# A change to a kernel

A Trainium2 kernel in raw Bass. Each change is traced through the code before it is run; then its result is given, and at the end why.

## The inputs

From the reference program:

~~~python
kernel_name = 'mk_gps_d1_gnn_r8_09e7db'
~~~

The reference program's inputs, by name, type and shape:

~~~text
x: float32 [6250, 512]
src: int32 [100000]
dst: int32 [100000]
L0_gnn_W_src: float32 [512, 512]
L0_gnn_b_src: float32 [512]
L0_gnn_W_dst: float32 [512, 512]
L0_gnn_b_dst: float32 [512]
L0_gnn_W_val: float32 [512, 512]
L0_gnn_b_val: float32 [512]
L0_gnn_attn_l: float32 [8, 64]
L0_gnn_attn_r: float32 [8, 64]
L0_mix_Wq: float32 [512, 512]
L0_mix_Wk: float32 [512, 512]
L0_mix_Wv: float32 [512, 512]
L0_mix_Wo: float32 [512, 512]
L0_mix_omega_q: float32 [64, 64]
L0_mix_omega_k: float32 [64, 64]
L0_ffn_gate_w: float32 [1, 512, 8]
L0_ffn_experts: float32 [8, 512, 512]
~~~

## The kernel

This version passes the check below. Parts that the changes do not touch are left out, as marked.

~~~python
import concourse.bass as bass
from concourse import mybir
from contextlib import ExitStack
FP32 = mybir.dt.float32
INT32 = mybir.dt.int32
BF16 = mybir.dt.bfloat16
ALU = mybir.AluOpType
ACT = mybir.ActivationFunctionType
AX = mybir.AxisListType
N, D = 6250, 512
E = 100000
H, F = 8, 64
P = 125
T = N // P
ET = E // P
KC = D // 128
GT = 2 * P
G = N // GT
C = H // 2
NCH = 16
CL = E // NCH
CT = CL // P
X = 8
# ... lines 24 to 31 left out
LAG = 5
NXI = 6
LOGLAG = 2
# ... lines 35 to 42 stand in the diff
EPS_PHI = 1e-8
FCLAMP = 50.0
FAR = -1.0e30
BITS = 30
SINK = 8
SCALE = F ** -0.5
class Steps:
    def __init__(self, eng, sem, passed=None):
        self.passed = passed
        self.eng, self.sem, self.base, self.n, self.i, self.per = eng, sem, 0, 0, 0, 0
# ... lines 53 to 58 left out
        self.base, self.n, self.i, self.per = self.base + trips * self.per, 0, 0, 0
    def done(self, ins, apart=False):
        self.n += 1
        ins.then_inc(self.sem, 1)
        self.eng.wait_ge(self.sem, self.i * self.per + self.base + self.n)
        if apart:
            self.eng.sem_inc(self.passed, 1)
# ... lines 66 to 69 left out
def staggered(eng, stages, steps=None, per=0):
# ... lines 71 to 89 left out
def gps_layer(nc, x, srcT, dstT, dst, W_src, b_src, W_dst, b_dst, W_val, b_val, attn_l, attn_r,
              Wq, Wk, Wv, Wo, omega_q, omega_k, gate_w, experts, out):
    ctx = ExitStack()
    with ctx:
        def sb(name, shape, dt=FP32):
            return ctx.enter_context(nc.sbuf_tensor(name, shape, dt))
        def sem(name):
            return ctx.enter_context(nc.semaphore(name))
        def dram(name, shape):
            return nc.dram_tensor(name, shape, FP32, kind="Internal").ap()
        el_tab = dram("el_tab", (N, H))
        er_tab = dram("er_tab", (N, H))
# ... lines 102 to 108 stand in the diff
        R2 = sb("R2", [128, 16384])
        xnT_all = R1[:, 0:KC * N].rearrange("p (k n) -> p k n", k=KC)
        scan_d = R1[:, 0:CL]
        scan_e = R1[:, CL:2 * CL]
        scan_m = R1[:, 2 * CL:3 * CL]
# ... lines 114 to 119 stand in the diff
        w_o = WS[0]
        ring = R2[0:P, 6400:6400 + RING * D].rearrange("p (s n) -> p s n", s=RING)
# ... lines 122 to 128 stand in the diff
        s_wsrc = R2[:, 6400:8448].rearrange("p (k n) -> p k n", k=KC)
        s_wdst = R2[:, 8448:10496].rearrange("p (k n) -> p k n", k=KC)
        s_prod = R2[:, 10496:12544].rearrange("p (k n) -> p k n", k=KC)
        s_al = R2[:, 12544:13056]
        s_ar = R2[:, 13056:13568]
        s_bs = R2[:, 13568:14080]
# ... lines 135 to 138 left out
        elr_all = negdst[:, :].rearrange("p (a t h) -> p a t h", a=2, h=H)
        ident = sb("ident", [128, 128])
        ones = sb("ones", [128, 128])
        halves = sb("halves", [128, 128])
        before = sb("before", [128, 128])
# ... lines 144 to 160 left out
        x_in = [wk(1024 * b, 1024).rearrange("p (j n) -> p j n", j=2) for b in range(NXI)]
        ln_st6 = [wk(6144 + 12 * b, 12).rearrange("p (j n) -> p j n", j=2) for b in range(2)]
        ln_mv = [wk(6168 + 4 * b, 4).rearrange("p (j n) -> p j n", j=2) for b in range(2)]
        ln_std = [wk(6176 + 2 * b, 2) for b in range(2)]
# ... lines 165 to 175 left out
        vout = R2[0:P, 14592:15616].rearrange("p (j n) -> p j n", j=2)
# ... lines 177 to 179 left out
        xm = wk(0, 1024).rearrange("p (j n) -> p j n", j=2)
# ... lines 181 to 199 left out
                                                  for a_ in (5100, 2600, 2200, 3000, 3400, 4000, 4400, 5500)]
        gT, hits = wk(5900, 4 * P), wk(3000, 4 * P)
        found, trial, miss, trialw = wk(4800, 1), wk(4802, 1), wk(4804, 1), wk(4810, P)
# ... lines 203 to 209 stand in the diff
        smi = sb("smi", [P, 4, X], INT32)
        xsn = [work[0:SLOT, D * s:D * (s + 1)] for s in range(2)]
        xsT = [work[:, 1024 + 448 * s:1472 + 448 * s] for s in range(2)]
        xs = [R1[0:SLOT, XW * q:XW * (q + 1)] for q in range(NX)]
        xs_tok = [a_.bitcast(INT32)[:, D + 3:D + 4] for a_ in xs]
        ys = [R1[0:SLOT, XW * NX + D * q:XW * NX + D * (q + 1)] for q in range(NX)]
        ps = ctx.enter_context(nc.psum_tensor("ps", [128, 8, 512], FP32))
        def two(b, rows=128):
            return ps[0:rows, b:b + 2, 0:500]
        def chunk(b, k, lo, n, rows=128):
            return ps[0:rows, b + k // 2, (k % 2) * GT + lo:(k % 2) * GT + lo + n]
        names = """elr_params omega_params xn_ready xnT_ready elr_ready idx_loaded val_params proj_params consts_ready
# ... lines 222 to 234 stand in the diff
        xT_loaded = [sem(f"xT_loaded{b}") for b in range(2)]
        val_written = [sem(f"val_written{j}") for j in range(2)]
        xm_in = [sem(f"xm_in{j}") for j in range(2)]
        xm_out = [sem(f"xm_out{j}") for j in range(2)]
# ... lines 239 to 244 stand in the diff
        @block.sync
        def _(sp_):
            eng = sp_
            wv4 = "(k p) n -> p k n"
# ... lines 249 to 257 stand in the diff
            for g in range(NXI):
                load_x(g)
            with nc.allow_non_contiguous_dma(reason="32-byte rows"):
                for g in range(G):
                    if g + NXI < G:
                        load_x(g + NXI)
                    if g >= LOGLAG + 1:
                        store_el(g - LOGLAG - 1)
                    if g == 10:
                        eng.wait_ge(S["consts_ready"], 2)
                        eng.dma_start(er_starts.rearrange("(p a r) h -> p a (r h)", p=P, a=16),
                                      blank[:, 0:400].unsqueeze(1).to_broadcast([P, 16, 400])).then_inc(S["er_zeroed"], 16)
                        eng.wait_ge(S["welr_ready"], 1)
                        eng.dma_start(w_k, Wk.rearrange(wv4, p=128)).then_inc(S["proj_params"], 16)
                    if g == 13:
                        eng.dma_start(w_vg, W_val.rearrange(wv4, p=128)).then_inc(S["val_params"], 16)
                        eng.dma_start(bval[:, :], b_val.partition_broadcast(P)).then_inc(S["val_params"], 16)
                        for o_, m_ in ((omk, omega_k), (omq, omega_q)):
                            for r in range(2):
                                eng.dma_start(o_[F * r:F * r + F, F * r:F * r + F], m_).then_inc(S["omega_params"], 16)
                    if g == 16:
                        for w_, m_ in ((w_v, Wv), (w_q, Wq)):
# ... lines 280 to 285 stand in the diff
                    eng.wait_ge(S["v_psum"], used)
                eng.dma_start(xT[b], xnT_all[:, :, bass.ds(g * GT, GT)]).then_inc(xT_loaded[b], 16)
# ... lines 288 to 294 stand in the diff
            def trip(i):
                load_xT(2 * i + 1, 1, 4 * i)
                store_val(2 * i, 0)
# ... lines 298 to 300 left out
                store_val(2 * i + 1, 1)
                zero_xs(4 * i + 2)
                zero_xs(4 * i + 3)
            trip(0)
            eng.wait_ge(S["er_ready"], 1)
            with nc.allow_non_contiguous_dma(reason="32-byte rows"):
                eng.dma_start(er_v, elr_all[:, 1, :, :]).then_inc(S["er_tab_written"], 16)
            with eng.Fori(1, G // 2) as i:
                trip(i)
            store_val(G - 1, 0)
            for t in range(T - 2, T):
                zero_xs(t)
            eng.dma_start(xs_tab[N:ROWS, :], blank[0:ROWS - N, :]).then_inc(S["zero_written"], 16)
            eng.wait_ge(S["lq_psum"], G)
            eng.dma_start(w_o, Wo.rearrange(wv4, p=128)).then_inc(S["wo_loaded"], 16)
            for j in range(2):
                eng.wait_ge(val_written[j], 16 * G)
            eng.wait_ge(S["er_started"], 16 * T)
            eng.wait_ge(S["chunk_er"], 16)
            eng.dma_start(er_starts[0:NCH, :], sm[0:NCH, 0, :]).then_inc(S["heads_written"], 16)
            eng.wait_ge(S["heads_written"], 16)
            eng.dma_start(R2[0:P, 8448:8448 + ET * H], er_starts.rearrange("(p r) h -> p (r h)", p=P)).then_inc(S["ert_loaded"], 16)
# ... lines 323 to 332 stand in the diff
            eng.wait_ge(S["wo_psum"], 2 * G)
            eng.wait_ge(S["attn_ready"], G)
            for c in range(NCH):
                eng.dma_start(scan_m[H * c:H * c + H, :].bitcast(INT32), dst[c * CL:(c + 1) * CL].partition_broadcast(H)).then_inc(S["dst_loaded"], 16)
# ... lines 337 to 343 left out
            def hold(sem_, value):
                eng.wait_ge(sem_, value)
                eng.sem_inc(S["sp_passed"], 1)
            def load_xm(t):
                hold(S["xm_back"], 16 * t)
                eng.dma_start(xmb[0:P, bass.ds(t % 4, 1), :].rearrange("p a n -> p (a n)"), rows(xm_tab, t)).then_inc(S["xm_back"], 16)
            def store_x1(t):
                hold(S["x1_ready"], t + 1)
                hold(S["x1_kept"], 16 * t)
                eng.dma_start(rows(out, t), acc[:, bass.ds(t, 1), 0:D].rearrange("p a n -> p (a n)")).then_inc(S["x1_kept"], 16)
# ... lines 354 to 368 left out
            def trip(i):
                for m in range(2 * XT):
                    n, q, r = 2 * XT * i + m, m % NX, 2 * i + m // NX
                    eng.wait_ge(out_written[q], 16 * r)
                    eng.dma_start(xs[q], xs_tab[bass.ds(n * SLOT, SLOT), :]).then_inc(xs_loaded[q], 16)
            trips(eng, X // 2, trip)
            for q in range(NX):
                eng.wait_ge(out_written[q], 16 * X)
        @block.gpsimd
# ... lines 378 to 385 stand in the diff
            eng.sem_inc(S["consts_ready"], 1)
            for t_ in (ident, halves, half2, before):
                st.done(eng.memset(t_[:, :], 0.0))
            for t_ in (kvb, kob, kvacc):
# ... lines 390 to 396 stand in the diff
                                      pattern=[[-1, 128]], channel_multiplier=1))
            for r in range(2):
# ... lines 399 to 429 stand in the diff
                                       in_=elr_all[:, 1, t, :], in_offset=None,
                                       bounds_check=E - 1, oob_is_err=False).then_inc(S["er_started"], 16)
            gather_logits(ERAT, ET)
            eng.wait_ge(S["xm_ready"], 2 * G)
            eng.wait_ge(S["wo_psum"], 2 * G)
            st.done(eng.iota(iota_f[0:P, :], pattern=[[1, P]], base=0, channel_multiplier=0, allow_small_or_imprecise_dtypes=True))
# ... lines 436 to 440 left out
            eng.sem_inc(S["iota_ready"], 1)
            for j in range(2):
                eng.wait_ge(val_written[j], 16 * G)
            def gather_pair(u):
                for s in range(2):
                    eng.indirect_dma_start(out=ring[:, (2 * u + s) % RING, :], out_offset=None, in_=val_tab[:, :],
                                           in_offset=bass.IndirectOffsetOnAxis(ap=src_i[:, 2 * u + s:2 * u + s + 1], axis=0))\
                        .then_inc(gathered[u % PAIRS], 16)
            def report(u):
                eng.wait_ge(gathered[u % PAIRS], 32 * (u // PAIRS + 1))
                eng.sem_inc(S["vals_ready"], 2)
# ... lines 452 to 467 left out
            for n in range(X * XT):
                q = n % NX
                eng.wait_ge(S["y_ready"], n + 1)
                eng.indirect_dma_start(out=out[:, :], out_offset=bass.IndirectOffsetOnAxis(ap=xs_tok[q], axis=0),
                                       in_=ys[q], in_offset=None,
                                       bounds_check=N - 1, oob_is_err=False).then_inc(out_written[q], 16)
        @block.tensor
        def _(pe):
            pe.sem_inc(S["tile_free"], RING)
            pe.sem_inc(S["onehot_free"], 2)
# ... lines 478 to 483 stand in the diff
                    pe.wait_ge(S["xnT_ready"], g - 1)
                for j in range(2):
                    pe.wait_ge(S["xn_ready"], 2 * g + j + 1)
                    for k in range(KC):
                        last = pe.transpose(chunk(2 * (s % 2), k, j * P, P), x_in[s][0:P, j, 128 * k:128 * k + 128], ident[0:P, 0:P])
                last.then_inc(S["xn_transposed"], 1)
            def logits(g, s):
                pe.wait_ge(S["xnT_ready"], g + 1)
                if not isinstance(g, int) or g >= 2:
                    pe.wait_ge(S["lt_copied"], g - 1)
                if isinstance(g, int) and g == 0:
                    pe.wait_ge(S["welr_ready"], 1)
                for k in range(KC):
                    last = mm(ps[0:2 * H, 4 + s, 0:GT], welr[:, k, :], xnT_all[:, k, bass.ds(g * GT, GT)], k == 0, k == KC - 1)
                last.then_inc(S["lt_psum"], 1)
            def turn_back(g, s):
# ... lines 500 to 505 stand in the diff
                last.then_inc(S["elr_psum"], 1)
            def trip(i):
                for b in range(NXI):
                    g = NXI * i + b
                    turn(g, b)
                    if not isinstance(g, int) or g >= 1:
# ... lines 512 to 528 left out
            def group(g, b, u):
# ... lines 530 to 536 left out
                def values(j):
                    pe.wait_ge(S["vg_read"], 2 * g + j)
# ... lines 539 to 544 left out
                    last.then_inc(S["v_psum"], 1)
# ... lines 546 to 630 left out
            def block_sums(c):
                lo = pe.value_load(hi_tab[0:1, bass.ds(c, 1)], min_val=0, max_val=ET // 2 - 1)
                hi = pe.value_load(hi_tab[0:1, bass.ds(c + 1, 1)], min_val=0, max_val=ET // 2 - 1)
# ... lines 634 to 666 left out
            def trip(i):
                pe.wait_ge(S["col_ready"], i + 1)
                mm(ps[0:P, 0, 0:X], ones[0:P, 0:P], sm[:, 0, :]).then_inc(S["col_psum"], 1)
            trips(pe, SINK, trip)
            pe.wait_ge(S["gA_ready"], 1)
            for k in range(4):
                n = min(128, T * X - 128 * k)
                last = pe.transpose(ps[0:n, 1, P * k:P * k + P], gA[:, 128 * k:128 * k + n], ident[0:P, 0:P])
            last.then_inc(S["gT_psum"], 1)
# ... lines 676 to 684 stand in the diff
                mm(ps[0:P, 2, 0:T * X], before[0:P, 0:P], win)
                mm(ps[0:P, 3, 0:T * X], ones[0:P, 0:P], win).then_inc(S["pre_psum"], 1)
            pe.wait_ge(S["experts_loaded"], 16 * X)
            def turn_xs(n, s):
                pe.wait_ge(S["xs_normed"], n + 1)
                pe.wait_ge(S["xsT_copied"], max(n - 1, 0) if isinstance(n, int) else n - 1)
# ... lines 691 to 693 left out
            def product(n, s, e_):
                pe.wait_ge(S["xsT_copied"], n + 1)
                pe.wait_ge(S["y_ready"], max(n - 1, 0) if isinstance(n, int) else n - 1)
# ... lines 697 to 699 left out
                last.then_inc(S["y_psum"], 1)
# ... lines 701 to 709 left out
            trip(X // 2 - 1, True)
        @block.scalar
        def _(act):
# ... lines 713 to 719 stand in the diff
                           (s_bs, b_src), (s_bd, b_dst)):
                act.dma_start(d_, a_.partition_broadcast(128)).then_inc(S["elr_params"], 16)
            act.dma_start(src_i[:, :], srcT).then_inc(S["idx_loaded"], 16)
            act.dma_start(dst_i[:, :], dstT).then_inc(S["idx_loaded"], 16)
            with nc.allow_non_contiguous_dma(reason="small"):
                act.dma_start(gw[:, :, :], gate_w.rearrange("o (k p) e -> p (o k) e", p=128)).then_inc(S["omega_params"], 16)
                act.dma_start(smi[0:NCH, 0, 0:1], dst.rearrange("(c r) -> c r", c=NCH)[:, 0:1]).then_inc(S["heads_loaded"], 16)
            act.wait_ge(S["consts_ready"], 2)
            def deviation(g, s):
                act.wait_ge(S["ln_var"], g + 1)
                fn(ln_std[s][0:P, :], ln_mv[s][0:P, :, 1], ACT.Sqrt, bias=eps[0:P, :]).then_inc(S["ln_std"], 1)
            def copy_xT(g, s):
                act.wait_ge(S["xn_transposed"], g + 1)
                fn(xnT_all[:, :, bass.ds(g * GT, GT)].rearrange("p (b q) n -> p b q n", q=2),
                   two(2 * s).rearrange("p b (q n) -> p b q n", q=2), ACT.Copy).then_inc(S["xnT_ready"], 1)
            def copy_lt(g, s):
                act.wait_ge(S["lt_psum"], g + 1)
                if not isinstance(g, int) or g >= 2:
                    act.wait_ge(S["elr_psum"], g - 1)
                fn(lt_sb[s], ps[0:2 * H, 4 + s, 0:GT], ACT.Copy).then_inc(S["lt_copied"], 1)
            def copy_logits(g, s):
                act.wait_ge(S["elr_psum"], g + 1)
# ... lines 742 to 762 left out
            def group(g):
# ... lines 764 to 767 left out
                def v_copy(j):
                    act.wait_ge(S["v_psum"], 2 * g + j + 1)
# ... lines 770 to 815 left out
            def block_onehots(c):
                lo = act.value_load(hi_tab[0:1, bass.ds(c, 1)], min_val=0, max_val=ET // 2 - 1)
                hi = act.value_load(hi_tab[0:1, bass.ds(c + 1, 1)], min_val=0, max_val=ET // 2 - 1)
# ... lines 819 to 823 left out
                fn(iota_f[0:P, :], iota_f[0:P, :], ACT.Identity, bias=one125[0:P, :]).then_inc(S["act_step"], 1)
                act.wait_ge(S["act_step"], 2 * (hi + c) + 2 + c + 1)
# ... lines 826 to 828 left out
            def copy_sums(c, hi):
                act.wait_ge(S["onehot_free"], 2 * (hi + c) + 2 + 2)
# ... lines 831 to 835 left out
            def deviation2(t):
                act.wait_ge(S["var_ready"], t + 1)
                fn(stds[0:P, bass.ds(t % 2, 1)], acc[:, bass.ds(t, 1), D + 1:D + 2].rearrange("p a n -> p (a n)"), ACT.Sqrt, bias=eps[0:P, :])\
                    .then_inc(S["std_ready"], 1)
# ... lines 840 to 844 left out
            def trip(i):
                for s in range(2):
                    n = 2 * i + s
                    act.wait_ge(S["xs_transposed"], n + 1)
                    act.wait_ge(S["y_psum"], max(n - 1, 0) if isinstance(n, int) else n - 1)
                    fn(xsT[s], ps[:, 4 + s, 0:KC * SLOT], ACT.Copy).then_inc(S["xsT_copied"], 1)
            trips(act, X * XT // 2, trip)
        @block.vector
# ... lines 853 to 890 stand in the diff
                st.done(v.tensor_scalar(slot_s[:, :], start, float(E), None, ALU.add))
                v.sem_inc(S["row_ready"], 1)
            def stats(g, b, u):
                v.wait_ge(x_loaded[b % NXI], 16 * (u + 1))
                for j in range(2):
                    st.done(v.bn_stats(out=ln_st6[b % 2][0:P, j, :], in_=x_in[b % NXI][0:P, j, :]), apart=True)
                    last = v.bn_aggr(out=ln_mv[b % 2][0:P, j, :], in_=ln_st6[b % 2][0:P, j, :])
                last.then_inc(S["ln_var"], 1)
            def norm(g, b):
                s_ = b % 2
                v.wait_ge(S["ln_std"], g + 1)
# ... lines 902 to 906 left out
            def fold_logit_weights():
# ... lines 908 to 915 left out
                v.sem_inc(S["welr_ready"], 1)
            def add_bias():
                v.wait_ge(S["elr_ready"], G)
                er_ = elr_all[:, 1, :, :]
                v.tensor_tensor(out=er_, in0=er_, in1=belr[:, 0:H].unsqueeze(1).to_broadcast([P, T, H]), op=ALU.add).then_inc(S["er_ready"], 1)
            def trip(i):
                if not isinstance(i, int):
                    st.loop(i, 3 * NXI)
                for b in range(NXI):
                    g = NXI * i + b
                    stats(g + 1, b + 1, i + (b + 1) // NXI)
# ... lines 927 to 944 stand in the diff
            v.wait_ge(S["val_params"], 32)
            v.wait_ge(S["consts_ready"], 2)
            def trip(g):
                st.loop(g, 3)
                def values(j):
                    v.wait_ge(S["vg_psum"], 2 * g + j + 1)
                    v.wait_ge(val_written[j], 16 * g)
                    v.tensor_tensor(out=vout[:, j, :], in0=ps[0:P, 2, :], in1=bval[:, :], op=ALU.add).then_inc(S["vg_read"], 1)
# ... lines 953 to 958 left out
                for j in range(2):
                    v.wait_ge(S["kexp_done"], 4 * g + 2 * j + 2)
# ... lines 961 to 970 left out
                v.wait_ge(S["lq_psum"], g + 1)
                v.tensor_scalar(ts2, two(2), EPS_PHI * EPS_PHI, None, ALU.max).then_inc(S["lq_read"], 1)
                v.wait_ge(S["qexp_done"], 2 * g + 2)
                st.done(v.tensor_scalar(ts2, ts2, EPS_PHI, None, ALU.max))
                v.tensor_tensor(out=xnT_all[:, :, bass.ds(g * GT, GT)], in0=ts3, in1=ts23, op=ALU.mult).then_inc(S["phiq_ready"], 1)
# ... lines 976 to 981 left out
            for r in range(2):
                h_ = slice(F * r, F * r + F)
                for c in range(C):
                    v.tensor_copy(kob[h_, c, h_], kv4[h_, c, 128:129].to_broadcast([F, F])).then_inc(S["dve_misc"], 1)
                v.tensor_copy(kvb[h_, :, h_], kv4[h_, :, h_]).then_inc(S["kvb_ready"], 4)
            v.wait_ge(S["dve_misc"], 2 * C)
            def divide(g):
                v.wait_ge(S["qkv_psum"], g + 1)
                st.done(v.reciprocal(rq.rearrange("p (b n) -> p b n", b=2), two(2)))
                v.wait_ge(S["wo_psum"], 2 * g)
                v.tensor_tensor(out=attnT.rearrange("p (b n) -> p b n", b=2), in0=two(0), in1=rq.rearrange("p (b n) -> p b n", b=2), op=ALU.mult)\
                    .then_inc(S["attn_ready"], 1)
            def add_x(g):
                for j in range(2):
                    v.wait_ge(S["wo_psum"], 2 * g + j + 1)
                    v.wait_ge(xm_in[j], 16 * (g + 1))
                    v.tensor_tensor(out=xm[0:P, j, :], in0=xm[0:P, j, :], in1=ps[0:P, 4 + j, :], op=ALU.add).then_inc(S["xm_ready"], 1)
# ... lines 999 to 1006 left out
            st.done(v.tensor_reduce(out=same[:, 0:X], in_=ident[:, :].rearrange("q (a b) -> q b a", b=X), axis=AX.X, op=ALU.add))
            for a_ in (8, 16, 32, 64):
                st.done(v.tensor_copy(same[:, a_:2 * a_], same[:, 0:a_]))
            v.wait_ge(S["idx_loaded"], 32)
            v.wait_ge(S["er_started"], 16 * T)
            v.wait_ge(S["er_tab_written"], 16)
            st.done(v.tensor_scalar(negdst[:, :], dst_i[:, :], -1.0, None, ALU.mult))
            v.sem_inc(S["negdst_ready"], 1)
            v.wait_ge(S["dst_loaded"], 16 * NCH)
            st.done(v.tensor_copy(scan_d, scan_m.bitcast(INT32)))
            v.sem_inc(S["dst_read"], 1)
# ... lines 1018 to 1020 left out
            st.done(v.tensor_tensor_scan(out=scan_x, data0=scan_p[:, 0:CL], data1=scan_m, initial=0.0, op0=ALU.mult, op1=ALU.add))
            v.wait_ge(S["el_t_copied"], NB)
# ... lines 1023 to 1030 left out
            v.sem_inc(S["ends_ready"], 1)
            v.wait_ge(S["f_psum"], 1)
            v.wait_ge(S["iota_ready"], 1)
# ... lines 1034 to 1036 left out
            v.sem_inc(S["cmp_ready"], 1)
# ... lines 1038 to 1040 left out
            v.sem_inc(S["hi_ready"], 1)
            v.wait_ge(S["ends_written"], 16 * (NCH + 1))
# ... lines 1043 to 1049 left out
            v.sem_inc(S["segmax_ready"], 1)
# ... lines 1051 to 1061 left out
            def messages(u):
                for s in range(2):
                    v.wait_ge(S["vals_ready"], 2 * u + s + 1)
                    r3 = ring[:, bass.ds((2 * u + s) % RING, 1), :].rearrange("p a (h f) -> p (a h) f", h=H)
                    w_ = EW[:, bass.ds(2 * u + s, 1), :].rearrange("p a h -> p (a h)").unsqueeze(2).to_broadcast([P, H, F])
                    v.tensor_tensor(out=r3, in0=r3, in1=w_, op=ALU.mult).then_inc(S["msg_ready"], 1)
            def block_messages(c):
                lo = v.value_load(hi_tab[0:1, bass.ds(c, 1)], min_val=0, max_val=ET // 2 - 1)
                hi = v.value_load(hi_tab[0:1, bass.ds(c + 1, 1)], min_val=0, max_val=ET // 2 - 1)
# ... lines 1071 to 1100 left out
                v.tensor_copy(x1_row(t, D, D + 2), mv[0:P, 0, :]).then_inc(S["var_ready"], 1)
# ... lines 1102 to 1115 left out
            def trip(i):
# ... lines 1117 to 1119 left out
                v.sem_inc(S["col_ready"], 1)
# ... lines 1121 to 1128 left out
            v.sem_inc(S["gA_ready"], 1)
# ... lines 1130 to 1133 left out
            v.wait_ge(S["gT_psum"], 1)
# ... lines 1135 to 1137 left out
            for i in range(BITS):
                b = BITS - 1 - i
                v.tensor_scalar(hits, gT, trial, 0.0, ALU.is_ge, ALU.add, accum_out=found).then_inc(S["cnt_ready"], 1)
                v.wait_ge(S["cnt_psum"], i + 1)
# ... lines 1142 to 1156 stand in the diff
            st.done(v.memset(keep3[:, :, 0:1], 0.0))
            def rank(r):
                v.sem_inc(S["pre_ready"], 1)
                v.wait_ge(S["pre_psum"], r + 1)
# ... lines 1161 to 1184 left out
            v.sem_inc(S["slots_ready"], 1)
            def norm_xs(n, m, r):
# ... lines 1187 to 1190 left out
                v.tensor_scalar(xsn[m % 2], x_[:, 0:D], x_[:, D:D + 1], x_[:, D + 1:D + 2], ALU.subtract, ALU.mult).then_inc(S["xs_normed"], 1)
            def finish(n, m):
                x_ = xs[m % NX]
                v.wait_ge(S["y_psum"], n + 1)
# ... lines 1195 to 1229 left out
~~~

## The check

Each version is built for the chip and then run in the instruction-level simulator with its race detector on. The run must end, and the outputs must be finite and agree with the reference within bounds. A version can fail by a data race, a semaphore race, a deadlock, NaN or inf, wrong values, a read of memory that it has not written, or a refusal by the build. The simulator fills memory that was never written with NaN and refuses most reads of bytes that still belong to an earlier tile. The race detector takes semaphore waits and drains, with what follows from them, as order. Queue order serves between TensorE's matmuls and transposes, except in the row-tile case below; on another engine it does not order a compute instruction's write after an earlier compute instruction's read, whatever the distance. It also counts as data races, when nothing orders them, two engines on one PSUM bank and 32-partition quadrant, reads included; two matmuls from different row tiles of one tiling mode into one bank and quadrant; and two Pool instructions in which different Q7 cores both read or both write the same 16 partitions, the cores being counted from each operand's start partition. A wait on an engine's compute instruction covers its earlier compute instructions. Most reads of SBUF or PSUM bytes last written under another tensor's name are refused, padding included.

## Change 1, to the kernel above

~~~diff
--- before.py
+++ after.py
@@ -35,8 +35,9 @@
 ERAT = 300
 XW = D + 4
 NX = XT
-TOPS = 25
-MIDS = ET // TOPS
+TC = 8
+TP = ET // TC
+HALF = T // 2
 TB = 4
 NB = -(-CT // TB)
 EPS_LN = 1e-5
@@ -102,7 +103,6 @@
         val_tab = dram("val_tab", (N, D))
         xm_tab = dram("xm_tab", (N, D))
         er_starts = dram("er_starts", (E, H))
-        start_tab = dram("start_tab", (P, T))
         ends_tab = dram("ends_tab", (128, 4))
         xs_tab = dram("xs_tab", (ROWS, XW))
         R1 = sb("R1", [128, 26024])
@@ -114,6 +114,8 @@
         scan_p = R1[:, 3 * CL:4 * CL + 1]
         acc = R1[0:P, 0:T * XW].rearrange("p (t n) -> p t n", t=T)
         acc_tok = R1[0:P, 0:T * XW].bitcast(INT32).rearrange("p (t n) -> p t n", t=T)[:, :, D + 3]
+        rcnt = sb("rcnt", [P, T])
+        rcnt_ = rcnt[:, :]
         EW = R2[0:P, 0:ET * H].rearrange("p (t h) -> p t h", h=H)
         WS = [R2[:, 6400 + 2048 * i:8448 + 2048 * i].rearrange("p (k n) -> p k n", k=KC) for i in range(4)]
         w_vg, w_k, w_v, w_q = WS
@@ -122,7 +124,12 @@
         ELP = R2[0:P, 0:ET * H].rearrange("p (g c h) -> p g c h", c=NCH, h=H)
         ert = R2[0:P, 8448:8448 + ET * H].rearrange("p (g c h) -> p g c h", c=NCH, h=H)
         scan_x = R2[:, 8448:8448 + CL]
-        tops = R2[0:P, 14592:14592 + ET].bitcast(INT32)
+        tops = rcnt_[0:TP, 0:TC].bitcast(INT32)
+        topf, top_hi, top_lo = [rcnt_[0:TP, TC * k:TC * k + TC] for k in (1, 2, 3)]
+        p_starts, t_iota = R2[0:TP, 2500:2500 + P + 1], R2[0:TP, 2700:2700 + T]
+        past = R2[0:TP, 0:TC * (P + 1)].rearrange("p (c q) -> p c q", c=TC)
+        in_p = R2[0:TP, 1010:1010 + TC * P].rearrange("p (c q) -> p c q", c=TC)
+        in_t = R2[0:TP, 2050:2050 + TC * T].rearrange("p (c q) -> p c q", c=TC)
         lt_sb = [R2[0:2 * H, 14592 + GT * s_:14592 + GT * s_ + GT] for s_ in range(2)]
         look = R2[0:P, 0:ET * H]
         exp_w = R2[:, 0:X * KC * D].rearrange("p (e k n) -> p e k n", e=X, k=KC)
@@ -203,7 +210,6 @@
         same = omk
         slot_s = sb("slot_s", [P, T], INT32)
         slot_g = sb("slot_g", [P, T], INT32)
-        rcnt = sb("rcnt", [P, T])
         noff = sb("noff", [P, T])
         tb = [sb(f"tb{i}", [P, T]) for i in range(3)]
         sm = sb("sm", [P, 8, X])
@@ -222,13 +228,13 @@
             row_ready er_tab_written er_zeroed er_ready heads_loaded heads_written el_written pe_passed lt_psum lt_copied ln_var ln_std elr_psum v_psum vg_read lq_psum wo_loaded er_started ert_loaded xm_ready wo_psum
             attn_ready dst_loaded ends_ready ends_written segmax_ready sp_passed xm_back x1_ready x1_kept
             block_summed experts_loaded scattered y_ready xs_normed xs_transposed
-            pool_step pool_passed tops_loaded node_ready looked_up starts_moved chunk_er logits_in iota_ready
+            pool_step pool_passed tops_loaded node_ready tops_below tops_psum looked_up starts_moved chunk_er logits_in iota_ready
             zero_written weights_kept tile_free vals_ready slots_ready onehot_free acc_free welr_ready
             xn_transposed v_ones fq_read kt_psum lq_read vg_psum v_copied fk_read fk_psum kt_copied qt_psum
             phi_ready kv_added kv_psum qt_copied fq_psum kvb_ready phiq_ready qkv_psum seg_t_psum negdst_ready
             f_psum cmp_ready hi_psum weights_ready weights_psum hi_ready msg_ready onehot_ready xT6_ready
             gate_read gate_psum xn2_ready xn2_transposed col_ready col_psum cnt_ready cnt_psum pre_ready
-            pre_psum gA_ready gT_psum trial_ready trial_psum xsT_copied y_psum act_step var_ready std_ready kexp_done qexp_done el_t_copied dst_read
+            pre_psum gA_ready gT_psum xsT_copied y_psum act_step var_ready std_ready kexp_done qexp_done el_t_copied dst_read
             er_t_copied shifted dve_step dve_passed dve_misc""".split()
         S = {n: sem(n) for n in names}
         x_loaded = [sem(f"x_loaded{b}") for b in range(NXI)]
@@ -239,6 +245,10 @@
         gathered = [sem(f"gathered{q}") for q in range(PAIRS)]
         xs_loaded = [sem(f"xs_loaded{q}") for q in range(NX)]
         out_written = [sem(f"out_written{q}") for q in range(NX)]
+        def by_tile(tab):
+            return tab.rearrange("(p t) n -> p t n", t=T)
+        def tile_rows(tab, t):
+            return by_tile(tab)[:, bass.ds(t, 1), :].rearrange("p a n -> p (a n)")
         def rows(tab, t):
             return tab[bass.ds(t * P, P), :]
         block = ctx.enter_context(nc.Block())
@@ -249,9 +259,8 @@
             def load_x(g):
                 if g >= NXI:
                     eng.wait_ge(S["xn_transposed"], g - NXI + 1)
-                eng.dma_start(x_in[g % NXI][0:P, :, :], x[g * GT:(g + 1) * GT, :].rearrange("(j p) n -> p j n", p=P)).then_inc(x_loaded[g % NXI], 16)
-            el_v = el_tab.rearrange("(t p) h -> p t h", p=P)
-            er_v = er_tab.rearrange("(t p) h -> p t h", p=P)
+                eng.dma_start(x_in[g % NXI][0:P, :, :], by_tile(x)[:, 2 * g:2 * g + 2, :]).then_inc(x_loaded[g % NXI], 16)
+            el_v, er_v = by_tile(el_tab), by_tile(er_tab)
             def store_el(g):
                 eng.wait_ge(S["elr_ready"], g + 1)
                 eng.dma_start(el_v[:, 2 * g:2 * g + 2, :], elr_all[:, 0, 2 * g:2 * g + 2, :]).then_inc(S["el_written"], 16)
@@ -280,6 +289,9 @@
                             eng.dma_start(w_, m_.rearrange(wv4, p=128)).then_inc(S["proj_params"], 16)
                 for g in range(G - LOGLAG - 1, G):
                     store_el(g)
+            eng.wait_ge(S["row_ready"], 2)
+            with nc.allow_non_contiguous_dma(reason="one column"):
+                eng.dma_start(tb[1][0:P - 1, T - 1:T], tb[0][1:P, 0:1]).then_inc(S["starts_moved"], 16)
             eng.wait_ge(S["xnT_ready"], G)
             def load_xT(g, b, used):
                 if used is not None:
@@ -288,7 +300,7 @@
             def store_val(g, b):
                 for j in range(2):
                     eng.wait_ge(S["vg_read"], 2 * g + j + 1)
-                    eng.dma_start(rows(val_tab, 2 * g + j), vout[:, j, :]).then_inc(val_written[j], 16)
+                    eng.dma_start(tile_rows(val_tab, 2 * g + j), vout[:, j, :]).then_inc(val_written[j], 16)
             load_xT(0, 0, None)
             def zero_xs(t):
                 eng.dma_start(rows(xs_tab, t), blank).then_inc(S["zero_written"], 16)
@@ -323,10 +335,10 @@
             def trip(g):
                 for j in range(2):
                     eng.wait_ge(xm_out[j], 16 * g)
-                    eng.dma_start(xm[0:P, j, :], rows(x, 2 * g + j)).then_inc(xm_in[j], 16)
+                    eng.dma_start(xm[0:P, j, :], tile_rows(x, 2 * g + j)).then_inc(xm_in[j], 16)
                 for j in range(2):
                     eng.wait_ge(S["xm_ready"], 2 * g + j + 1)
-                    eng.dma_start(rows(xm_tab, 2 * g + j), xm[0:P, j, :]).then_inc(xm_out[j], 16)
+                    eng.dma_start(tile_rows(xm_tab, 2 * g + j), xm[0:P, j, :]).then_inc(xm_out[j], 16)
             trips(eng, G, trip)
             for j in range(2):
                 eng.wait_ge(xm_out[j], 16 * G)
@@ -378,8 +390,11 @@
         def _(eng):
             st = Steps(eng, S["pool_step"], S["pool_passed"])
             node, start, nxt = noff[:, :], tb[0][:, :], tb[1][:, :]
-            st.done(eng.iota(node, pattern=[[P, T]], base=0, channel_multiplier=1, allow_small_or_imprecise_dtypes=True))
+            st.done(eng.iota(node, pattern=[[1, T]], base=0, channel_multiplier=T, allow_small_or_imprecise_dtypes=True))
+            st.done(eng.iota(p_starts, pattern=[[T, P + 1]], base=0, channel_multiplier=0, allow_small_or_imprecise_dtypes=True))
+            st.done(eng.iota(t_iota, pattern=[[1, T]], base=0, channel_multiplier=0, allow_small_or_imprecise_dtypes=True))
             st.done(eng.memset(nxt, float(E)))
+            st.done(eng.memset(ones[:, :], 1.0))
             eng.sem_inc(S["node_ready"], 1)
             for t_ in (omk, omq):
                 st.done(eng.memset(t_[:, :], 0.0))
@@ -390,7 +405,6 @@
                 st.done(eng.memset(t_[:, :, :], 0.0))
             st.done(eng.memset(blank[:, XW - 1:XW], 1.0e9))
             st.done(eng.memset(eps[:, :], EPS_LN))
-            st.done(eng.memset(ones[:, :], 1.0))
             st.done(eng.affine_select(out=ident[:, :], in_=ident[:, :], compare_op=ALU.not_equal, fill=1.0, base=0,
                                       pattern=[[-1, 128]], channel_multiplier=1))
             st.done(eng.affine_select(out=before[:, :], in_=before[:, :], compare_op=ALU.is_ge, fill=1.0, base=0,
@@ -399,31 +413,24 @@
                 st.done(eng.memset(halves[F * r:F * r + F, F * r:F * r + F], 1.0))
                 st.done(eng.memset(half2[F * r:F * r + F, r:r + 1], 1.0))
             eng.sem_inc(S["consts_ready"], 1)
-            for n, tab_ in enumerate((dstT[0:1, :].rearrange("o (a b) -> (o a) b", b=MIDS), dst.rearrange("(a b) -> a b", b=P))):
-                w_ = tab_.shape[1]
-                eng.wait_ge(S["row_ready"], n + 1)
-                for t in range(T):
-                    eng.indirect_dma_start(out=look[:, w_ * t:w_ * t + w_].bitcast(INT32), out_offset=None, in_=tab_,
-                                           in_offset=bass.IndirectOffsetOnAxis(ap=slot_g[:, t:t + 1], axis=0)).then_inc(S["looked_up"], 16)
-            eng.wait_ge(S["row_ready"], 3)
-            eng.dma_start(start_tab, start).then_inc(S["starts_moved"], 16)
+            eng.wait_ge(S["row_ready"], 1)
+            for t in range(T):
+                eng.indirect_dma_start(out=look[:, P * t:P * t + P].bitcast(INT32), out_offset=None, in_=dst.rearrange("(a b) -> a b", b=P),
+                                       in_offset=bass.IndirectOffsetOnAxis(ap=slot_g[:, t:t + 1], axis=0)).then_inc(S["looked_up"], 16)
+            eng.wait_ge(S["row_ready"], 2)
             eng.wait_ge(S["el_written"], 16 * G)
             eng.wait_ge(S["idx_loaded"], 32)
             def gather_logits(lo, hi):
                 for t in range(lo, hi):
                     eng.indirect_dma_start(out=ELP[:, t % CT, t // CT, :], out_offset=None, in_=el_tab[:, :],
                                            in_offset=bass.IndirectOffsetOnAxis(ap=src_i[:, t:t + 1], axis=0)).then_inc(S["logits_in"], 16)
-            gather_logits(0, 4)
-            eng.wait_ge(S["starts_moved"], 16)
-            eng.dma_start(nxt[0:P - 1, :], start_tab[1:P, :]).then_inc(S["starts_moved"], 16)
-            eng.dma_start(nxt[P - 1:P, 0:T - 1], start_tab[0:1, 1:T]).then_inc(S["starts_moved"], 16)
-            gather_logits(4, ERAT)
+            gather_logits(0, ERAT)
             eng.wait_ge(S["er_tab_written"], 16)
             eng.wait_ge(S["heads_loaded"], 16)
             eng.indirect_dma_start(out=sm[0:NCH, 0, :], out_offset=None, in_=er_tab[:, :],
                                    in_offset=bass.IndirectOffsetOnAxis(ap=smi[0:NCH, 0, 0:1], axis=0)).then_inc(S["chunk_er"], 16)
             eng.wait_ge(S["er_zeroed"], 16)
-            eng.wait_ge(S["row_ready"], 4)
+            eng.wait_ge(S["row_ready"], 3)
             eng.wait_ge(S["er_ready"], 1)
             for t in range(T):
                 eng.indirect_dma_start(out=er_starts[:, :], out_offset=bass.IndirectOffsetOnAxis(ap=slot_s[:, t:t + 1], axis=0),
@@ -478,6 +485,12 @@
             pe.sem_inc(S["acc_free"], 2)
             def mm(o, l, r, start=True, stop=True):
                 return pe.matmul(o, l, r, start=start, stop=stop)
+            pe.wait_ge(S["node_ready"], 1)
+            pe.wait_ge(S["tops_below"], 1)
+            for c in range(TC):
+                mm(ps[0:P, 7, 0:T], past[:, c, 0:P], ones[0:TP, 0:T], c == 0, False)
+                last = mm(ps[0:P, 7, 0:T], in_p[:, c, :], in_t[:, c, :], False, c == TC - 1)
+            last.then_inc(S["tops_psum"], 1)
             pe.wait_ge(S["consts_ready"], 2)
             def turn(g, s):
                 if not isinstance(g, int) or g >= 2:
@@ -500,6 +513,8 @@
                 pe.wait_ge(S["lt_copied"], g + 1)
                 if not isinstance(g, int) or g >= 2:
                     pe.wait_ge(S["elr_ready"], g - 1)
+                if isinstance(g, int) and g == 1:
+                    pe.wait_ge(S["row_ready"], 1)
                 pe.sem_inc(S["pe_passed"], 1)
                 for j in range(2):
                     last = pe.transpose(ps[0:P, 6 + s, 16 * j:16 * j + 16], lt_sb[s][:, j * P:j * P + P], ident[0:2 * H, 0:2 * H])
@@ -676,9 +691,9 @@
             for i in range(BITS):
                 pe.wait_ge(S["cnt_ready"], i + 1)
                 mm(ps[:, 2, 0:1], same[:, :], found).then_inc(S["cnt_psum"], 1)
-            pe.wait_ge(S["trial_ready"], 1)
-            pe.transpose(ps[0:P, 1, 0:X], trialw[0:X, :], ident[0:X, 0:X]).then_inc(S["trial_psum"], 1)
             pe.wait_ge(S["cnt_ready"], BITS + 1)
+            pe.transpose(ps[0:P, 1, 0:X], trialw[0:X, :], ident[0:X, 0:X]).then_inc(S["cnt_psum"], 1)
+            pe.wait_ge(S["cnt_ready"], BITS + 2)
             mm(ps[0:P, 2, 0:X], ones[0:P, 0:P], sm[:, 1, :]).then_inc(S["cnt_psum"], 1)
             for r in range(2):
                 pe.wait_ge(S["pre_ready"], r + 1)
@@ -713,7 +728,7 @@
             st = Steps(act, S["act_step"])
             fn = act.activation
             wv4 = "(k p) n -> p k n"
-            act.dma_start(tops, dstT[0, :].partition_broadcast(P)).then_inc(S["tops_loaded"], 16)
+            act.dma_start(tops, dstT[0, :].rearrange("(p c) -> p c", c=TC)).then_inc(S["tops_loaded"], 16)
             act.dma_start(s_wsrc, W_src.rearrange(wv4, p=128)).then_inc(S["elr_params"], 16)
             act.dma_start(s_wdst, W_dst.rearrange(wv4, p=128)).then_inc(S["elr_params"], 16)
             for d_, a_ in ((s_al, attn_l.rearrange("h f -> (h f)")), (s_ar, attn_r.rearrange("h f -> (h f)")),
@@ -853,38 +868,40 @@
         def _(v):
             st = Steps(v, S["dve_step"], S["dve_passed"])
             node, start, nxt, tmp = noff[:, :], tb[0][:, :], tb[1][:, :], tb[2][:, :]
-            def below(row, n, out_):
-                l3 = look[:, 0:T * n].rearrange("p (t n) -> p t n", n=n)
-                st.done(v.tensor_tensor(out=l3, in0=row, in1=node.unsqueeze(2).to_broadcast([P, T, n]), op=ALU.is_lt))
-                st.done(v.tensor_reduce(out=out_, in_=l3, axis=AX.X, op=ALU.add))
-            def look_at(n):
-                return look[:, 0:T * n].bitcast(INT32).rearrange("p (t n) -> p t n", n=n)
-            def first_top():
+            def first_tile():
                 v.wait_ge(S["node_ready"], 1)
                 v.wait_ge(S["tops_loaded"], 16)
-                top_row = tops.rearrange("p (a b) -> p a b", b=MIDS)[:, :, 0]
-                below(top_row.unsqueeze(1).to_broadcast([P, T, TOPS]), TOPS, start)
-                st.done(v.tensor_scalar(start, start, -1.0, 0.0, ALU.add, ALU.max))
+                st.done(v.tensor_copy(topf, tops))
+                st.done(v.tensor_tensor(out=past, in0=topf.unsqueeze(2).to_broadcast([TP, TC, P + 1]),
+                                        in1=p_starts.unsqueeze(1).to_broadcast([TP, TC, P + 1]), op=ALU.is_lt))
+                st.done(v.tensor_reduce(out=top_hi, in_=past[:, :, 1:P + 1], axis=AX.X, op=ALU.add))
+                st.done(v.scalar_tensor_tensor(out=top_lo, in0=top_hi, scalar=float(T), in1=topf, op0=ALU.mult, op1=ALU.add))
+                st.done(v.tensor_scalar(top_lo, top_lo, float(-N), None, ALU.add))
+                st.done(v.tensor_tensor(out=in_p, in0=past[:, :, 1:P + 1], in1=past[:, :, 0:P], op=ALU.subtract))
+                st.done(v.tensor_tensor(out=in_t, in0=top_lo.unsqueeze(2).to_broadcast([TP, TC, T]),
+                                        in1=t_iota.unsqueeze(1).to_broadcast([TP, TC, T]), op=ALU.is_lt))
+                v.sem_inc(S["tops_below"], 1)
+                v.wait_ge(S["tops_psum"], 1)
+                st.done(v.tensor_scalar(start, ps[0:P, 7, 0:T], -1.0, 0.0, ALU.add, ALU.max))
                 st.done(v.tensor_copy(slot_g[:, :], start))
                 v.sem_inc(S["row_ready"], 1)
-            def first_tile():
-                v.wait_ge(S["looked_up"], 16 * T)
-                below(look_at(MIDS), MIDS, tmp)
-                st.done(v.scalar_tensor_tensor(out=start, in0=start, scalar=float(MIDS), in1=tmp, op0=ALU.mult, op1=ALU.add))
-                st.done(v.tensor_scalar(start, start, -1.0, 0.0, ALU.add, ALU.max))
-                st.done(v.tensor_copy(slot_g[:, :], start))
-                v.sem_inc(S["row_ready"], 1)
-            def first_edge():
-                v.wait_ge(S["looked_up"], 32 * T)
-                below(look_at(P), P, tmp)
+            def first_edge(lo, hi):
+                v.wait_ge(S["looked_up"], 16 * hi)
+                n_ = hi - lo
+                l3 = look[:, P * lo:P * hi].rearrange("p (t n) -> p t n", n=P)
+                i3 = look[:, P * lo:P * hi].bitcast(INT32).rearrange("p (t n) -> p t n", n=P)
+                st.done(v.tensor_tensor(out=l3, in0=i3, in1=node[:, lo:hi].unsqueeze(2).to_broadcast([P, n_, P]), op=ALU.is_lt))
+                st.done(v.tensor_reduce(out=tmp[:, lo:hi], in_=l3, axis=AX.X, op=ALU.add))
+            def all_edges():
                 st.done(v.scalar_tensor_tensor(out=start, in0=start, scalar=float(P), in1=tmp, op0=ALU.mult, op1=ALU.add))
                 v.sem_inc(S["row_ready"], 1)
             def first_row():
                 st.done(v.tensor_scalar(tmp, start, float(CL), None, ALU.is_ge))
                 for c in range(2, NCH):
                     st.done(v.scalar_tensor_tensor(out=tmp, in0=start, scalar=float(c * CL), in1=tmp, op0=ALU.is_ge, op1=ALU.add))
-                v.wait_ge(S["starts_moved"], 48)
-                st.done(v.tensor_tensor(out=nxt, in0=start, in1=nxt, op=ALU.is_lt))
+                st.done(v.tensor_tensor(out=nxt[:, 0:T - 1], in0=start[:, 0:T - 1], in1=start[:, 1:T], op=ALU.is_lt))
+                v.wait_ge(S["starts_moved"], 16)
+                st.done(v.tensor_tensor(out=nxt[:, T - 1:T], in0=start[:, T - 1:T], in1=nxt[:, T - 1:T], op=ALU.is_lt))
                 st.done(v.tensor_scalar(start, start, float(NCH), float(-E), ALU.mult, ALU.add))
                 st.done(v.scalar_tensor_tensor(out=start, in0=tmp, scalar=float(1 - NCH * CL), in1=start, op0=ALU.mult, op1=ALU.add))
                 st.done(v.tensor_tensor(out=start, in0=start, in1=nxt, op=ALU.mult))
@@ -927,18 +944,19 @@
                     norm(g, b)
                     if isinstance(g, int) and g == 1:
                         fold_logit_weights()
-            first_top()
+            first_tile()
             stats(0, 0, 0)
             trip(0)
             st.n -= 3 * NXI
             with v.Fori(1, G // NXI - 1) as i:
                 trip(i)
             st.end(G // NXI - 1)
-            first_tile()
+            first_edge(0, HALF)
             trip(G // NXI - 1)
             norm(G - 1, 0)
+            first_edge(HALF, T)
+            all_edges()
             add_bias()
-            first_edge()
             first_row()
             v.wait_ge(S["xn_transposed"], G)
             v.memset(vext[:, :, :, 128:129], 1.0).then_inc(S["v_ones"], 1)
@@ -1142,15 +1160,15 @@
                 st.done(v.tensor_scalar(miss_i, ps[:, 2, 0:1], float(CAP), float(1 << b), ALU.is_lt, ALU.mult))
                 st.done(v.scalar_tensor_tensor(out=trial_i, in0=miss_i, scalar=(1 << b) >> 1, in1=trial_i,
                                                op0=ALU.bitwise_or, op1=ALU.bitwise_xor))
-            v.tensor_copy(trialw[0:X, :], trial[0:X, :].to_broadcast([X, P])).then_inc(S["trial_ready"], 1)
-            v.wait_ge(S["trial_psum"], 1)
+            v.tensor_copy(trialw[0:X, :], trial[0:X, :].to_broadcast([X, P])).then_inc(S["cnt_ready"], 1)
+            v.wait_ge(S["cnt_psum"], BITS + 1)
             st.done(v.tensor_copy(sm[:, 5, :], ps[0:P, 1, 0:X]))
             cf = over_t(sm[:, 5, :])
             st.done(v.tensor_tensor(out=te(sel), in0=te(gA), in1=cf, op=ALU.is_gt))
             st.done(v.tensor_tensor(out=te(win), in0=te(gA), in1=cf, op=ALU.is_equal))
             st.done(v.tensor_reduce(out=sm[:, 1, :], in_=et(sel), axis=AX.X, op=ALU.add))
             v.sem_inc(S["cnt_ready"], 1)
-            v.wait_ge(S["cnt_psum"], BITS + 1)
+            v.wait_ge(S["cnt_psum"], BITS + 2)
             st.done(v.tensor_scalar(sm[:, 3, :], ps[0:P, 2, 0:X], -1.0, float(CAP), ALU.mult, ALU.add))
             keep3 = keep.rearrange("p (e t) -> p e t", e=X)
             st.done(v.memset(keep, 1.0))
~~~

### Trace

1. The hunks, in diff order.
   - Constants: TC=8, TP=800/8=100, HALF=25.
   - `start_tab` is dropped, and `rcnt` is declared earlier.
   - `tops` moves into `rcnt`, and `topf`, `top_hi` and `top_lo` are new there. `past`, `in_p`, `in_t`, `p_starts` and `t_iota` lie in R2 columns 0 to 2749.
   - Semaphores: `tops_below` and `tops_psum` are added, and `trial_ready` and `trial_psum` are removed.
   - `by_tile` and `tile_rows` change the node of (p, t) from t*125+p to p*50+t for x, el, er, val and xm.
   - Sync gains a one-column DMA from `tb[0]` to `tb[1]`.
   - Pool has new iotas, an earlier `ones` memset, one lookup batch on `looked_up` in place of two, and no start moves.
   - PE has 16 matmuls into bank 7 and a `row_ready` wait before the transposes of g=1.
   - ACT loads `tops` as [100, 8].
   - Vector has a new `first_tile`, and `first_edge` is split at HALF.
   - The trial transpose moves onto `cnt_ready` and `cnt_psum`.

2. Is the new count of tile tops right? Take a top v = 50a + b. `past[q]` is v < 50q, so columns 0 to 124 times ones give 1 where a < p. `top_hi` sums q = 1 to 125, which is 125-a. `top_lo` = 50(125-a) + v - 6250 = b. `in_p` is 1 only at q = a, and `in_t` is b < t. The product plus the first term is v < 50p + t, which is the new `node`. Sums stay at or below 800, exact in fp32. The arithmetic closes.

3. Shapes and space. Each lhsT is [100, 125] and each rhs [100, 50], and the output [125, 50] fits bank 7. `past` ends at 1008, `in_p` spans 1010 to 2010, `in_t` 2050 to 2450, `p_starts` 2500 to 2626 and `t_iota` 2700 to 2750, all disjoint. The columns in `rcnt` reach 32 of 50. Only c = 0 starts the group and the other 15 matmuls accumulate, as the Trainium skill's PSUM page requires of one group in a bank. No other group is open in bank 7 then.

4. Who writes these bytes first? Pool writes the iotas and `ones` under `st.done` before `node_ready`. Vector waits for that and for `tops_loaded` 16. PE waits for `node_ready` 1 and `tops_below` 1. Vector reads bank 7 after `tops_psum`. The lookup overwrites R2 columns 0 to 6249 only after `row_ready` 1, which follows PE's reads. For g=1 the transposes into bank 7 wait for `row_ready` 1. These orders hold.

5. Does the new node order reach every consumer? Columns of `xnT_all` are permuted alike for keys, values and queries, and xm reads x and writes xm_tab through the same `tile_rows`. val, el and er are stored by node number and gathered by node number, and `load_xm` reads plain node rows. The scatter pairs `slot_s[:, t]` with `elr_all[:, 1, t, :]`, both p*50+t. The writer of `acc_tok` is in left-out lines, so nothing is concluded from it.

6. The next starts. Within a partition the next node is column t+1, and for t = 49 it is `start[p+1, 0]`, which the sync DMA moves after `row_ready` 2. Partition 124 keeps E. Vector meanwhile writes `nxt[:, 0:49]`, while the DMA writes column 49 only. Vector waits for `starts_moved` 16 before it reads that column and before it overwrites `start`. One DMA increments that semaphore, so 16 means all its data landed.

7. Could the sync wait for `row_ready` 2 deadlock? It stands after all x loads and el stores. Vector reaches `all_edges` needing x loads, ACT's deviations and Pool's lookups, none of which needs a later sync step. `row_ready` counts 1 in `first_tile`, 2 in `all_edges`, 3 in `first_row`, and Pool's waits 1, 2, 3 match. No cycle appears.

8. The trial transpose. Vector's increments make `cnt_ready` 31 for `trialw` and 32 for `sm[:, 1, :]`, and PE waits for BITS+1 = 31 and then 32. `cnt_psum` gives 31 and 32, and Vector waits for 31 and 32. Each step waits for the other, so the counts are unambiguous.

9. The lookup split. Pool runs `for t in range(T)` with `indirect_dma_start(out=look[:, P * t:P * t + P]...` and `.then_inc(S["looked_up"], 16)`, 50 DMAs with no wait between them. Before the change the waits were 16*T and 32*T, the second batch being issued only after `row_ready` 2. Each wait therefore asked for everything outstanding.

10. Now `first_edge(0, HALF)` does `v.wait_ge(S["looked_up"], 16 * hi)` with hi = 25, so 400, while as many as 50 DMAs worth 800 can be in flight. Must the 400 come from t = 0 to 24? The Trainium skill's DMA page says a DMA's semaphore counts engine completions, that engines finish independently, and that with two DMAs in flight on one semaphore a later one's early increments can fill an earlier one's count. For instance, t = 24 may give 15 and t = 25 one, and 400 is reached with part of t = 24 missing. One Pool queue does not repair this, since the page says nothing orders DMAs across the 16 engines.

11. Does anything else order them? Pool goes straight from t = 24 to t = 25 and on to t = 49, with no intervening wait. Vector's other waits between (`x_loaded`, `ln_std`) concern other data. Vector then reads `look[:, 0:3125]` as integers and overwrites it in place with the comparison, so a late gather is also a data race on those bytes. The second half waits for 800, the full count, and is sound. Elsewhere `gathered` has one semaphore per slot and `x_loaded` one per buffer, so the visible stream waits do not rely on such a partial count.

12. Weighing. The arithmetic, memory and event counts of the new layout trace clean. The wait for 400 of 800 on `looked_up` is the fault: increments from different DMAs can meet it on any schedule, since all 50 are issued with no wait between them. The detector should name that as a semaphore race, with the data race on `look` as its consequence. The forecast is a semaphore race.

Verdict before the run: it fails with a semaphore race (chance of passing: 9 in 100).

### Result

The version failed with a semaphore race.

~~~text
SemaphoreRace: DVE (I-11828) waits for semaphore $151 looked_up >= 400, which can be met by Pool (I-717) (incremented it to 16), Pool (I-720) (incremented it to 32), Pool (I-723) (incremented it to 48), Pool (I-726) (incremented it to 64), Pool (I-729) (incremented it to 80), Pool (I-732) (incremented it to 96), Pool (I-735) (incremented it to 112), Pool (I-738) (incremented it to 128), Pool (I-741) (incremented it to 144), Pool (I-744) (incremented it to 160), Pool (I-747) (incremented it to 176), Pool (I-750) (incremented it to 192), Pool (I-753) (incremented it to 208), Pool (I-756) (incremented it to 224), Pool (I-759) (incremented it to 240), Pool (I-762) (incremented it to 256), Pool (I-765) (incremented it to 272), Pool (I-768) (incremented it to 288), Pool (I-771) (incremented it to 304), Pool (I-774) (incremented it to 320), Pool (I-777) (incremented it to 336), Pool (I-780) (in
~~~

## Trying a fix

Step 10 found this: the message's DVE wait for `looked_up >= 400` is `16 * hi` at HALF = 25, and its Pool increments belong to the unbroken lookup loop; the list is cut at 320. Pool must hold the second half until 400 is reached.

~~~diff
--- before.py
+++ after.py
@@ -416,4 +416,6 @@
             eng.wait_ge(S["row_ready"], 1)
             for t in range(T):
+                if t == HALF:
+                    eng.wait_ge(S["looked_up"], 16 * HALF)
                 eng.indirect_dma_start(out=look[:, P * t:P * t + P].bitcast(INT32), out_offset=None, in_=dst.rearrange("(a b) -> a b", b=P),
                                        in_offset=bass.IndirectOffsetOnAxis(ap=slot_g[:, t:t + 1], axis=0)).then_inc(S["looked_up"], 16)
~~~

At Pool's new wait only 25 lookups exist, so 400 means all of them landed, and every later increment is ordered after those that Vector's first wait counts. Vector's second wait still asks for the full 800. The wait needs no new semaphore and nothing from Vector beyond `row_ready` 1, so no cycle arises. The remaining risk is a fault in the new node order or in the reuse of `rcnt` that left-out lines hide. Chance of passing: 80 in 100.

The patched version passed the check.

The run confirms that, with `eng.wait_ge(S["looked_up"], 16 * HALF)` on Pool, the check finds no race and the outputs agree; the patched version was not run on a chip. The message's list is not cut at 320, as said above: its last complete entry is 336, and it breaks off in the next. The patch cures the fault but adds more order than needed: the gathers of the two halves touch disjoint columns of `look`, and their overlap in flight is given up. A second semaphore for t >= HALF would keep it, if the kernel has one to spare.

## Why change 1 failed

The rule comes from the Trainium skill's DMA page: engines finish independently, so a wait on a semaphore that DMAs in flight share can be filled by a later DMA. Before the change Vector's first wait asked for 16 * T, and the second batch was issued only after `row_ready` 2. A chip could be harmed too: the page records stale data, in one test program on trn2, from two DMAs in flight sharing a semaphore.

On a chip: not run.

The trace in hindsight. The forecast was right. Step 10 decided it, with steps 9 and 11 in support. Recounted: 16 × 25 = 400, 16 × 50 = 800, and 384 + 15 + 1 = 400. The arithmetic of steps 2 and 3 also holds: 8 × 126 = 1008, and 50(125 - a) + v - 6250 = b. Step 5 left the writer of `acc_tok` open as a left-out line; the patched version passed with that line untouched, so the check found no fault in it. Step 11 is loose in one place: `gathered[u % PAIRS]` serves a pair of ring slots, not one slot, and `report` waits for 32, the full count of that pair.

To carry over. When a wait for a whole batch of DMAs is split into a wait for its first part, check whether later DMAs of the batch can be in flight on the same semaphore before the first part has landed; a partial count then does not show which DMAs landed.
